# A change to a kernel

A Trainium2 kernel in Tile for eight cores. Each change is traced through the code before it is run; then its result is given, and at the end why.

## The inputs

From the reference program:

~~~python
kernel_name = 'mk_adj_preln_d2_adj_r2_3fe8db'
~~~

The reference program's inputs, by name, type and shape, before any split over the cores:

~~~text
x: bfloat16 [4096, 128]
adj: bfloat16 [4096, 4096]
L0_gnn_W_msg: bfloat16 [128, 128]
L0_gnn_b_msg: bfloat16 [128]
L0_gnn_W_ih: bfloat16 [384, 128]
L0_gnn_W_hh: bfloat16 [384, 128]
L0_gnn_b_ih: bfloat16 [384]
L0_gnn_b_hh: bfloat16 [384]
L1_gnn_beta: bfloat16 [1]
~~~

## The kernel

This version passes the check below.

~~~python
import re
import concourse.tile as tile
from concourse import mybir
BF = mybir.dt.bfloat16
F32 = mybir.dt.float32
ACTF = mybir.ActivationFunctionType
OP = mybir.AluOpType
ENG = mybir.EngineType
GROUPS = [list(range(8))]
CORES = ("core_a", "core_b", "hbm")
NEG = 1e9
N, D, T, R = 4096, 128, 4, 8
PW = 258
SAFE = 40.0
D_UNITS = [(0, 0), (0, 1), (1, 0), (1, 1), (1, 2), (3, 3)]
F_UNITS = [(0, 2), (0, 3), (1, 3), (2, 0), (2, 2), (2, 3), (3, 0), (3, 2)]
E_UNITS = [(t, q) for t in range(T) for q in range(T) if (t, q) not in D_UNITS + F_UNITS]
EF_UNITS = E_UNITS + F_UNITS
ORDER = """
    amax01 tr01@0 tr00@1 tr03@2 amax00 amax02 amax03 h_tr@3 amx0 tr02@4 ev03:ACT dg0:ACT ev02:ACT ev00:DVE xh
    ev01:DVE agg00@5 drow00 agg01 agg02 agg03 tr10@6 w_tr@2 tr11@1 aggc0:ACT h_cp w_cp amax11 ev10:DVE amb0@4 amax10
    agg10@0 msg0 tr13@3 ev11:ACT drow01 ambc0:DVE w_half amax13 relu0:ACT amax12 amx1 tr12@6 ev13:ACT gpre0 gate0
    dsub02:POOL tr20@2 rz0 ev12:ACT agg11 tr21@4 amax21 t1a0 w10:ACT v1a0 t1b0 nn0 ev20:ACT agg12 drow12 agg13
    wn0:POOL aggc1:ACT gpre1 v1b0:DVE amax22 msg1 amax23 dg1:DVE amax31 xn0:POOL ev21:ACT bst0 relu1:ACT tr22@1
    dsub03:POOL ev22:ACT tr23@5 bag0 gate1 amax20 agg20@3 amb1@6 pin00 uu0 sq0:ACT pwa0 agg21 rz1 ev23:ACT amax33
    pin10 agg22 tr32@2 w11:POOL amx2 pwb0 t1a1 agg23 drow11 v1a1 tr30@4 t1b1 n20:ACT nn1 v1b1:DVE tr31@0 ev32:DVE
    ambc1:ACT wn1:DVE amax30 xn1:POOL ntr0@1 aggc2:ACT msg2 gpre2 dg2:ACT bst1 ev30:ACT ncp0:DVE h20:POOL relu2:DVE
    snd0 bag1 tr33@5 gate2 pin01 ev31:ACT uu1 agg30@6 rz2 qcp0:DVE pwa1 ev33:ACT agg31 sq1:DVE pin11 w12:ACT t1a2
    v1a2 t1b2 pwb1 agg32 nn2 n21:ACT amb2@2 amax32 agg33 h21:DVE ntr1@1 wn2:DVE gpre3 amx3 v1b2:POOL xn2:DVE
    aggc3:ACT drow10 dg3:ACT ncp1:DVE bst2 snd1 ambc2:ACT bag2 msg3 pin02 oo0@4 relu3:ACT qcp1:ACT S001@3 uu2 pwa2
    sq2:DVE gate3 rz3 pin12 S000@0 amb3@5 t1a3 X001 oo1@1 S101@2 v1a3 w13:ACT pwb2 t1b3 ambc3:ACT S100@6 nn3 n22:DVE
    X000 ntr2@3 wn3:DVE O001 v1b3:POOL xn3:DVE h22:POOL S010@5 bst3 S110@0 ncp2:ACT qcp2:ACT snd2 bag3 pin03 uu3 X100
    S011@3 sq3:DVE pin13 X010 X101 S210@6 pwb3 dsub32:DVE X011 S111@5 O010 X110 O000 n23:DVE ntr3@2 dsub21:DVE pwa3
    S211@3 ncp3:ACT X210 S020@0 S121@2 S120@6 h23:POOL snd3 dsub13:DVE O011 qcp3:ACT X111 S311@5 drow33 X120
    dsub23:POOL O100 G020 dsub31:DVE X121 S021@6 dsub30:DVE X020 X311 O101 S031@2 G021 S331@0 X021 G031 S130@5 O110
    X211 S131@6 dsub22:POOL O120 X031 G130 S030@3 G131 X130 O020 X131 O111 S321@2 X331 G030 O121 O130 S300@5 dexp21
    O021 G321 G300 X030 S301@6 dsub20:POOL X300 G301 S310@0 O031 O131 S320@3 rc1 O030 S330@5 X301 fo1 S221@1 X310
    S200@6 so1 G320 X320 M210:POOL S230@0 rc0 fo0 X321 X330 G221 G200 O331 M211:POOL S220@4 O300 oo2@3 S201@2 G230
    so0 G220 dexp31 X221 X220 O330 O320 O301 wr1 X230 O321 O210 O211 G201 S231@5 X200 M310:DVE O220 G231 O221 O310
    M311:POOL O311 X201 X231 O230 O200 rc3 fo3 so3 O201 O231 rc2 fo2 so2 wr2 wr3
"""
def input_shard_spec():
    return {"x": (CORES, None), "adj": (CORES, None)}
class Plan:
    def __init__(self):
        self.items = {}
    def add(self, name, eng, dur, deps, fn=None, **kw):
        engs = eng if isinstance(eng, dict) else {eng: dur}
        self.items[name] = (next(iter(engs)), fn)
    def pool(self, name, bufs):
        pass
    def run(self):
        entries = [re.fullmatch(r"(\w+?)(?::([A-Z]+))?(?:@(\d))?", entry).groups() for entry in ORDER.split()]
        assert sorted(name for name, _, _ in entries) == sorted(n for n, (_, fn) in self.items.items() if fn)
        for name, eng, bank in entries:
            first, fn = self.items[name]
            self.bank = int(bank or 0)
            fn(eng or first)
def kernel(tc, ins, outs):
    nc = tc.nc
    out = outs[0]
    with (
        tc.sbuf_pool(name="const", bufs=1) as cp,
        tc.sbuf_pool(name="work", bufs=3) as wp,
        tc.sbuf_pool(name="prob", bufs=8) as pp,
        tc.psum_pool(name="pso", bufs=1) as po,
    ):
        hall = cp.tile([128, R, T * D], BF, name="hall")
        pieces = [cp.tile([128, R, PW], BF, name=f"piece{q}") for q in range(T)]
        oalls = [cp.tile([128, R, 2, D], BF, name=f"oall{q}") for q in range(T // 2)]
        banks = [po.tile([128, 512], F32, name=f"bank{k}") for k in range(7)]
        fold = cp.tile([64, R, 2, D], BF, name="fold")
        late = cp.tile([128, R, T * D], BF, name="late")
        with (
            tc.collective(replica_groups=GROUPS,
                          shared_outs=[hall[:]] + [p[:] for p in pieces] + [o[:] for o in oalls] + [late[:], fold[:]],
                          sems=11) as cc,
        ):
          with tc.manual_schedule(engines={ENG.PE, ENG.DVE, ENG.Activation, ENG.Pool, ENG.SP}):
            def send_all(k, dst, src):
                inc = cc.remote_dma_broadcast_einops(dst, src, remote_sem=cc.sems[k], repeat="R p f -> S p R f")
                cc.wait_inc(cc.sems[k], inc, acquire=[dst])
            xt = cp.tile([128, T, D], BF, name="xt")
            nc.sync.dma_start(out=xt[:, 0:3, :], in_=ins["x"][0:384].rearrange("(p t) d -> p t d", t=3))
            nc.scalar.dma_start(out=xt[:, 3, :], in_=ins["x"][384:512])
            A = cp.tile([128, T, N], BF, name="A")
            adj_v = ins["adj"][0:384].rearrange("(p t) j -> t p j", t=3)
            def load_a(t, c):
                return nc.sync.dma_start(out=A[:, t, c * 2048:(c + 1) * 2048],
                                         in_=(adj_v[t] if t < 3 else ins["adj"][384:512])[:, c * 2048:(c + 1) * 2048])
            load_a(0, 0)
            load_a(0, 1)
            ones = cp.tile([128, 128], BF, name="ones")
            nc.vector.memset(ones[:], 1.0)
            wst = cp.tile([128, 7, 128], BF, name="wst")
            epst = cp.tile([128, 1], F32, name="epst")
            nc.vector.memset(epst[:], 1e-5)
            warm = cp.tile([128, 2], F32, name="warm")
            nc.scalar.activation(warm[:, 0:1], epst[:], ACTF.Sqrt)
            ident = cp.tile([128, 128], BF, name="ident")
            nc.gpsimd.memset(ident[:], 0.0)
            nc.gpsimd.affine_select(out=ident[:], in_=ident[:], compare_op=OP.not_equal, fill=1.0,
                                    base=0, pattern=[[-1, 128]], channel_multiplier=1)
            brow = cp.tile([128, 512], BF, name="brow")
            nc.vector.memset(brow[:], 0.0)
            bmc = cp.tile([128, 1], BF, name="bmc")
            beta = cp.tile([128, 1], BF, name="beta")
            nc.gpsimd.dma_start(out=brow[0:1, 0:384], in_=ins["L0_gnn_b_ih"][:].unsqueeze(0))
            nc.gpsimd.dma_start(out=brow[0:1, 384:512], in_=ins["L0_gnn_b_hh"][256:384].unsqueeze(0))
            nc.gpsimd.dma_start(out=brow[1:2, 0:256], in_=ins["L0_gnn_b_hh"][0:256].unsqueeze(0))
            nc.gpsimd.dma_start(out=bmc[:], in_=ins["L0_gnn_b_msg"][:].unsqueeze(1))
            nc.gpsimd.dma_start(out=beta[:], in_=ins["L1_gnn_beta"][:].unsqueeze(0).to_broadcast([128, 1]))
            mhalf = cp.tile([128, 4], F32, name="mhalf")
            nc.vector.memset(mhalf[:], -0.5)
            send = [cp.tile([128, PW], BF, name=f"send{t}") for t in range(T)]
            for _ in range(9):
                nc.tensor.matmul(banks[5][:], ones[:], ones[:].unsqueeze(1).to_broadcast([128, 4, 128]),
                                 start=True, stop=True)
            st = cp.tile([128, T, 6], F32, name="st")
            mv = cp.tile([128, T, 2], F32, name="mv")
            for t in range(T):
                nc.vector.bn_stats(st[:, t, :], xt[:, t, :])
            for t in range(T):
                nc.vector.bn_aggr(mv[:, t, :], st[:, t, :])
            sd = cp.tile([128, T], F32, name="sd")
            rstd = cp.tile([128, T], F32, name="rstd")
            nc.scalar.activation(sd[:], mv[:, :, 1], ACTF.Sqrt, bias=epst[:])
            xc = cp.tile([128, T, D], BF, name="xc")
            for t in (0, 1, 2):
                nc.vector.tensor_scalar(xc[:, t, :], xt[:, t, :], mv[:, t, 0:1], 0.0, op0=OP.subtract, op1=OP.max)
            nc.vector.reciprocal(rstd[:], sd[:])
            nc.vector.tensor_scalar(xc[:, 3, :], xt[:, 3, :], mv[:, 3, 0:1], 0.0, op0=OP.subtract, op1=OP.max)
            h = cp.tile([128, T, D], BF, name="h")
            nc.scalar.mul(h[:, 0, :], xc[:, 0, :], rstd[:, 0:1])
            nc.vector.tensor_scalar_mul(h[:, 1, :], xc[:, 1, :], rstd[:, 1:2])
            send_all(0, hall[:, :, 0:2 * D], h[:, 0:2, :].rearrange("p t d -> p (t d)"))
            nc.scalar.mul(h[:, 3, :], xc[:, 3, :], rstd[:, 3:4])
            last_h = nc.vector.tensor_scalar_mul(h[:, 2, :], xc[:, 2, :], rstd[:, 2:3])
            nc.scalar.activation(warm[:, 1:2], epst[:], ACTF.Tanh)
            send_all(10, hall[:, :, 2 * D:], h[:, 2:4, :].rearrange("p t d -> p (t d)"))
            for t in range(1, T):
                for c in range(2):
                    if (t, c) == (1, 1):
                        nc.sync.dma_start(out=wst[:, 0, :], in_=ins["L0_gnn_W_msg"][:, :])
                        nc.sync.dma_start(out=wst[:, 1:4, :], in_=ins["L0_gnn_W_ih"].rearrange("(p g) d -> p g d", g=3))
                        nc.sync.dma_start(out=wst[:, 4:7, :], in_=ins["L0_gnn_W_hh"].rearrange("(p g) d -> p g d", g=3))
                    ld = load_a(t, c)
                    tc.add_manual_dep(ld.ins, last_h.ins.name,
                                      mybir.DependencyInfo(mybir.DependencyClass.Sync, mybir.DependencyReason.DATA),
                                      reason="send first")
            for t in range(T):
                nc.gpsimd.memset(send[t][:, 128:130], 1.0)
            xh = cp.tile([128, T, D], F32, name="xh")
            wT = cp.tile([128, 7 * 128], BF, name="wT")
            bmf = cp.tile([128, 1], F32, name="bmf")
            bsc = cp.tile([128, 1], F32, name="bsc")
            sqb = cp.tile([128, 1], F32, name="sqb")
            flag = cp.tile([128, 1], mybir.dt.int32, name="flag")
            hT = cp.tile([128, T, 128], BF, name="hT")
            AT = cp.tile([128, T, T, R, 128], BF, name="AT")
            Ar = A[:].rearrange("i t (r j) -> i t r j", r=R)
            A3 = Ar[:, :, :, 0:384].rearrange("i t r (p q) -> i t r q p", q=3)
            def block(t, r, q):
                return A3[:, t, r, q, :] if q < 3 else Ar[:, t, r, 384:512]
            x1 = cp.tile([128, T, D], F32, name="x1")
            qT = cp.tile([128, T, 128], BF, name="qT")
            am4 = cp.tile([128, T, 4], F32, name="am4")
            nam = cp.tile([128, T], F32, name="nam")
            Dr = cp.tile([128, len(D_UNITS), R, 128], BF, name="Dr")
            ET = cp.tile([128, len(EF_UNITS), R, 128], BF, name="ET")
            amB = cp.tile([128, T, 128], BF, name="amB")
            ob = cp.tile([128, T, D], BF, name="ob")
            rec = cp.tile([128, T], F32, name="rec")
            Ob = po.tile([128, 512], F32, name="Ob")
            O = [None, None, None, Ob[:, 0:129]]
            V = {}
            P = Plan()
            P.pool("tp", 4)
            P.pool("ch", 2)
            P.pool("P", 8)
            P.pool("EC", 3)
            P.pool("dT", 3)
            mm = lambda *a, **k: nc.tensor.matmul(*a, skip_group_check=True, **k)
            v, s, g_, pe = "DVE", "ACT", "POOL", "PE"
            def bank32():
                return banks[P.bank][:].rearrange("p (k i) -> p k i", k=4)
            def bank16():
                return banks[P.bank][:].bitcast(BF).rearrange("p (k i) -> p k i", k=8)
            def on(eng):
                return {v: nc.vector, g_: nc.gpsimd}[eng]
            def copy(eng, dst, src):
                if eng == v:
                    nc.vector.tensor_copy(dst, src)
                else:
                    nc.scalar.copy(dst, src)
            def w_tr(e):
                V["pw"] = bank16()
                for k in range(7):
                    nc.tensor.transpose(V["pw"][:, k, :], wst[:, k, :], ident[:])
            def w_cp(e):
                pw = V["pw"]
                copy(e, wT[:, 0:128], pw[:, 0, :])
                copy(e, wT[:, 128:512].rearrange("d (p g) -> d g p", g=3), pw[:, 1:4, :])
                copy(e, wT[:, 512:896].rearrange("d (p g) -> d g p", g=3), pw[:, 4:7, :])
            def w_half(e):
                nc.vector.tensor_scalar_mul(wT[:, 768:896], wT[:, 768:896], 0.5)
                nc.vector.tensor_scalar_mul(brow[0:1, 384:512], brow[0:1, 384:512], 0.5)
                nc.vector.tensor_scalar_mul(bsc[:], beta[:], 1.0 / NEG)
                nc.vector.tensor_mul(sqb[:], beta[:], beta[:])
                nc.vector.tensor_scalar(flag[:], sqb[:], SAFE * SAFE, None, op0=OP.is_gt)
                nc.vector.tensor_copy(bmf[:], bmc[:])
            def h_tr(e):
                V["ph"] = bank16()
                for t in range(T):
                    nc.tensor.transpose(V["ph"][:, t, :], h[:, t, :], ident[:])
            P.add("w_tr", pe, 0.46, [], w_tr, take="tp", release=11.1)
            P.add("w_cp", s, 0.9, ["w_tr"], w_cp, free=["w_tr"])
            P.add("w_half", v, 0.6, ["w_cp"], w_half, release=8.5)
            P.add("xh", v, 0.62, [], lambda e: nc.vector.scalar_tensor_tensor(
                xh[:], h[:], 0.5, xt[:], op0=OP.mult, op1=OP.add), release=5.2)
            P.add("h_tr", pe, 0.27, [], h_tr, take="tp", release=5.2)
            P.add("h_cp", v, 0.35, ["h_tr"], lambda e: copy(e, hT[:], V["ph"][:, 0:T, :]), free=["h_tr"])
            P.add("hall", "N0", 0.1, [], release=8.6)
            arrive = {(0, 0): 4.3, (0, 1): 5.6, (1, 0): 10.55, (1, 1): 12.9, (2, 0): 14.5, (2, 1): 16.1,
                      (3, 0): 17.7, (3, 1): 19.25}
            for (t, c), when in arrive.items():
                P.add(f"A{t}{c}", f"N{t}{c}", 0.1, [], release=when)
            def layer0(t):
                def tr(g):
                    def f(e):
                        ps = V["ps", t, g] = bank16()
                        for k in range(8):
                            nc.tensor.transpose(ps[:, k, :], block(t, g * 2 + k % 2, k // 2), ident[:])
                    return f
                def ev(g):
                    return lambda e: copy(e, AT[:, t, :, g * 2:g * 2 + 2, :],
                                          V["ps", t, g][:].rearrange("p (q r) i -> p q r i", q=T))
                def agg(g):
                    def f(e):
                        if g == 0:
                            V["ch", t] = banks[P.bank]
                        for k in range(8):
                            q, r = k // 2, g * 2 + k % 2
                            nc.tensor.matmul(V["ch", t][:, 0:128], hall[:, r, q * D:(q + 1) * D], AT[:, t, q, r, :],
                                             start=(g == 0 and k == 0), stop=(g == 3 and k == 7))
                    return f
                for g in range(4):
                    P.add(f"tr{t}{g}", pe, 0.53, [f"A{t}{g // 2}"], tr(g), take="tp")
                    P.add(f"ev{t}{g}", {v: 0.6, s: 0.9}, 0, [f"tr{t}{g}"], ev(g), free=[f"tr{t}{g}"])
                for g in range(4):
                    P.add(f"agg{t}{g}", pe, 0.53, [f"ev{t}{g}", "hall"] + ([f"agg{t}{g - 1}"] if g else []), agg(g),
                          take="tp" if g == 0 else None)
                def w(name, width=128, dt=F32):
                    if (name, t) not in V:
                        V[name, t] = wp.tile([128, width], dt, name=name, bufs=4)
                    return V[name, t]
                def step(name, eng, dur, deps, fn, **kw):
                    P.add(f"{name}{t}", eng, dur, [f"{d}{t}" if f"{d}{t}" in P.items else d for d in deps],
                          fn, **kw)
                def aggc(e):
                    copy(e, w("aggT", 128, BF)[:], V["ch", t][:, 0:128])
                def msg(e):
                    mm(V["ch", t][:, 0:128], wT[:, 0:128], w("aggT")[:], start=True, stop=True)
                def gpre(e):
                    mm(Ob[:], ones[:], brow[:], start=True, stop=False)
                    mm(Ob[:, 0:256], hT[:, t, :], wT[:, 512:768], start=False, stop=False)
                    mm(Ob[:, 384:512], hT[:, t, :], wT[:, 768:896], start=False, stop=True)
                def relu(e):
                    if e == s:
                        nc.scalar.activation(w("msgT", 128, BF)[:], V["ch", t][:, 0:128], ACTF.Relu, bias=bmf[:])
                    else:
                        nc.vector.tensor_scalar(w("msgT", 128, BF)[:], V["ch", t][:, 0:128], bmf[:], 0.0,
                                                op0=OP.add, op1=OP.max)
                def gate(e):
                    mm(Ob[:, 0:384], w("msgT")[:], wT[:, 128:512], start=False, stop=True)
                def rz(e):
                    nc.scalar.activation(w("rz", 256)[:], Ob[:, 0:256], ACTF.Tanh, scale=0.5)
                def t1a(e):
                    nc.vector.scalar_tensor_tensor(w("t1")[:], w("rz")[:, 0:128], 1.0, Ob[:, 384:512],
                                                   op0=OP.add, op1=OP.mult)
                def t1b(e):
                    nc.vector.tensor_add(w("t1")[:], w("t1")[:], Ob[:, 256:384])
                def nn(e):
                    nc.scalar.activation(w("nn")[:], w("t1")[:], ACTF.Tanh)
                def w1(e):
                    if e == s:
                        nc.scalar.activation(w("w1")[:], w("rz")[:, 128:256], ACTF.Copy, bias=0.5, scale=-0.5)
                    else:
                        on(e).tensor_scalar(w("w1")[:], w("rz")[:, 128:256], -0.5, 0.5, op0=OP.mult, op1=OP.add)
                def v1a(e):
                    nc.vector.scalar_tensor_tensor(w("v1")[:], w("rz")[:, 128:256], 0.5, h[:, t, :],
                                                   op0=OP.mult, op1=OP.mult)
                def v1b(e):
                    on(e).tensor_add(w("v1")[:], w("v1")[:], xh[:, t, :])
                def wn(e):
                    on(e).tensor_mul(w("w1")[:], w("w1")[:], w("nn")[:])
                def xn(e):
                    on(e).tensor_add(x1[:, t, :], w("w1")[:], w("v1")[:])
                def bst(e):
                    nc.vector.bn_stats(w("st2", 6)[:], x1[:, t, :])
                def bag(e):
                    nc.vector.bn_aggr(w("mv2", 2)[:], w("st2")[:])
                def uu(e):
                    nc.vector.tensor_scalar(w("u")[:], x1[:, t, :], w("mv2")[:, 0:1], 0.0, op0=OP.subtract, op1=OP.max)
                def pin0(e):
                    nc.vector.tensor_scalar_add(w("pin", 2)[:, 0:1], w("mv2")[:, 1:2], 1e-5)
                def pwa(e):
                    nc.gpsimd.tensor_tensor(w("pout", 1)[:], w("pin")[:, 0:1], mhalf[:, 0:1], op=OP.pow)
                def sq(e):
                    if e == v:
                        nc.vector.scalar_tensor_tensor(w("usq")[:], w("u")[:], 1.0, w("u")[:], op0=OP.mult, op1=OP.mult,
                                                       accum_out=w("su", 1)[:])
                    else:
                        nc.scalar.activation(w("usq")[:], w("u")[:], ACTF.Square, accum_out=w("su", 1)[:])
                def pin1(e):
                    nc.vector.scalar_tensor_tensor(w("pin")[:, 1:2], w("pin")[:, 0:1], 1e-7, w("su")[:],
                                                   op0=OP.mult, op1=OP.add)
                def pwb(e):
                    nc.gpsimd.tensor_tensor(w("poun", 1)[:], w("pin")[:, 1:2], mhalf[:, 0:1], op=OP.pow)
                def n2(e):
                    if e == s:
                        nc.scalar.mul(w("n2", 128, BF)[:], w("u")[:], w("poun")[:])
                    else:
                        nc.vector.tensor_scalar_mul(w("n2", 128, BF)[:], w("u")[:], w("poun")[:])
                def h2(e):
                    if e == v:
                        nc.vector.tensor_scalar_mul(send[t][:, 0:128], w("u")[:], w("pout")[:])
                    elif e == g_:
                        nc.gpsimd.tensor_scalar(send[t][:, 0:128], w("u")[:], w("pout")[:], 0.0, op0=OP.mult, op1=OP.add)
                    else:
                        nc.scalar.mul(send[t][:, 0:128], w("u")[:], w("pout")[:])
                def ntr(e):
                    V["pn", t] = bank16()
                    nc.tensor.transpose(V["pn", t][:, 0, :], w("n2")[:], ident[:])
                def ncp(e):
                    copy(e, send[t][:, 130:258], V["pn", t][:, 0, :])
                def qcp(e):
                    if e == s:
                        nc.scalar.mul(qT[:, t, :], send[t][:, 130:258], bsc[:])
                    else:
                        nc.vector.tensor_scalar_mul(qT[:, t, :], send[t][:, 130:258], bsc[:])
                def snd(e):
                    send_all(1 + t, pieces[t][:], send[t][:])
                C = 2.0
                step("aggc", {s: 0.16, v: 0.2}, 0, [f"agg{t}3"], aggc, bias=C)
                step("msg", pe, 0.07, ["aggc", "w_cp"], msg, bias=C)
                step("gpre", pe, 0.48, ["h_cp", "w_half", f"agg{t}3"] + ([f"t1b{t - 1}"] if t else []), gpre, bias=C)
                step("relu", {v: 0.26, s: 0.25}, 0, ["msg", "w_half"], relu, bias=C, free=[f"agg{t}0"])
                step("gate", pe, 0.2, ["relu", "gpre"], gate, bias=C)
                step("rz", s, 0.26, ["gate"], rz, bias=C)
                step("t1a", v, 0.2, ["rz"], t1a, bias=C)
                step("t1b", v, 0.2, ["t1a"], t1b, bias=C)
                step("nn", s, 0.2, ["t1b"], nn, bias=C)
                step("w1", {v: 0.135, g_: 0.26, s: 0.2}, 0, ["rz"], w1, bias=C)
                step("v1a", v, 0.2, ["rz"], v1a, bias=C)
                step("v1b", {v: 0.2, g_: 0.41}, 0, ["v1a", "xh"], v1b, bias=C)
                step("wn", {v: 0.2, g_: 0.41}, 0, ["w1", "nn"], wn, bias=C)
                step("xn", {v: 0.2, g_: 0.41}, 0, ["wn", "v1b"], xn, bias=C)
                step("bst", v, 0.2, ["xn"], bst, bias=C)
                step("bag", v, 0.08, ["bst"], bag, bias=C)
                step("uu", v, 0.2, ["bag"], uu, bias=C)
                step("pin0", v, 0.07, ["bag"], pin0, bias=C)
                step("pwa", g_, 0.5, ["pin0"], pwa, bias=C)
                step("sq", {v: 0.22, s: 0.3}, 0, ["uu"], sq, bias=C)
                step("pin1", v, 0.07, ["pin0", "sq"], pin1, bias=C)
                step("pwb", g_, 0.5, ["pin1"], pwb, bias=C)
                step("n2", {v: 0.2, s: 0.29}, 0, ["pwb"], n2, bias=C)
                step("h2", {v: 0.2, s: 0.29, g_: 0.34}, 0, ["pwa", "uu"], h2, bias=C)
                step("ntr", pe, 0.07, ["n2"], ntr, take="tp", bias=C)
                step("ncp", {s: 0.16, v: 0.2}, 0, ["ntr"], ncp, free=[f"ntr{t}"], bias=C)
                step("qcp", {v: 0.16, s: 0.29}, 0, ["ncp"], qcp, bias=C)
                step("snd", g_, 0.3, ["h2", "ncp"], snd, bias=C)
                step("xfer", "Q", 1.47, ["snd"], None, release=18.3)
                step("got", f"N{t}", 0.35, ["xfer"], None)
                def amax(c):
                    def f(e):
                        junk = wp.tile([128, 1024], BF, name="junk", bufs=1)
                        nc.vector.tensor_scalar(junk[:], A[:, t, c * 1024:(c + 1) * 1024], -1.0, None,
                                                op0=OP.mult, op1=OP.min, accum_out=am4[:, t, c:c + 1])
                    return f
                def amx(e):
                    nc.vector.tensor_reduce(nam[:, t:t + 1], am4[:, t, :], op=OP.min, axis=mybir.AxisListType.X)
                def dg(e):
                    if e == s:
                        nc.scalar.mul(w("dg", 128, BF)[:], ident[:], nam[:, t:t + 1])
                    else:
                        nc.vector.tensor_scalar_mul(w("dg", 128, BF)[:], ident[:], nam[:, t:t + 1])
                def amb(e):
                    V["pb", t] = banks[P.bank]
                    nc.tensor.matmul(V["pb", t][:, 0:128], ones[:], w("dg")[:], start=True, stop=True)
                def ambc(e):
                    copy(e, amB[:, t, :], V["pb", t][:, 0:128])
                for c in range(4):
                    P.add(f"amax{t}{c}", v, 0.6, [f"A{t}{c // 2}"], amax(c))
                step("amx", v, 0.1, [f"amax{t}{c}" for c in range(4)], amx)
                step("dg", {v: 0.16, s: 0.29}, 0, ["amx"], dg)
                step("amb", pe, 0.07, ["dg"], amb, take="tp")
                step("ambc", {s: 0.16, v: 0.2}, 0, ["amb"], ambc, free=[f"amb{t}"])
            for t in range(T):
                layer0(t)
            cnt = [0] * T
            def unit(t, q):
                is_d, is_f = (t, q) in D_UNITS, (t, q) in F_UNITS
                def drow(e):
                    nc.gpsimd.tensor_scalar(Dr[:, D_UNITS.index((t, q)), :, :], block(t, slice(0, R), q), 1.0, nam[:, t:t + 1],
                                            op0=OP.mult, op1=OP.add)
                def dsub(e):
                    if is_f:
                        dst = ET[:, EF_UNITS.index((t, q)), :, :]
                    else:
                        V["dT", t, q] = wp.tile([128, R, 128], BF, name="dT", bufs=4)
                        dst = V["dT", t, q][:]
                    on(e).tensor_add(dst, AT[:, t, q, :, :],
                                         amB[:, t, :].unsqueeze(1).to_broadcast([128, R, 128]))
                def dexp(e):
                    nc.scalar.activation(ET[:, EF_UNITS.index((t, q)), :, :], V["dT", t, q][:], ACTF.Exp, scale=NEG)
                def smm(half):
                    def f(e):
                        S = V["S", t, q, half] = bank32()
                        for k in range(4):
                            r = half * 4 + k
                            nc.tensor.matmul(S[:, k, :], pieces[q][:, r, 130:258], qT[:, t, :],
                                             start=True, stop=not is_d)
                            if is_d:
                                nc.tensor.matmul(S[:, k, :], Dr[:, D_UNITS.index((t, q)), r, :], ident[:],
                                                 start=False, stop=True)
                    return f
                def ex(half):
                    def f(e):
                        S = V["S", t, q, half]
                        if is_f:
                            V["P", t, q, half] = pp.tile([128, 4, 128], BF, name="P")
                            nc.scalar.activation(V["P", t, q, half][:], S[:], ACTF.Exp, scale=NEG)
                        elif is_d:
                            V["P", t, q, half] = pp.tile([128, 4, 128], BF, name="P")
                            nc.scalar.activation(V["P", t, q, half][:], S[:], ACTF.Exp, scale=NEG)
                        else:
                            V["EC", t, q, half] = wp.tile([128, 4, 128], BF, name="EC", bufs=6)
                            nc.scalar.activation(V["EC", t, q, half][:], S[:], ACTF.Exp, scale=NEG)
                    return f
                def fadd(half):
                    def f(e):
                        nc.vector.tensor_add(V["S", t, q, half][:], V["S", t, q, half][:],
                                             ET[:, EF_UNITS.index((t, q)), half * 4:half * 4 + 4, :])
                    return f
                def pm(half):
                    def f(e):
                        V["P", t, q, half] = pp.tile([128, 4, 128], BF, name="P")
                        on(e).tensor_mul(V["P", t, q, half][:], V["EC", t, q, half][:],
                                             ET[:, EF_UNITS.index((t, q)), half * 4:half * 4 + 4, :])
                    return f
                def omm(half):
                    def f(e):
                        for k in range(4):
                            mm(O[t], V["P", t, q, half][:, k, :], pieces[q][:, half * 4 + k, 0:129],
                               start=(cnt[t] == 0), stop=(cnt[t] == 31))
                            cnt[t] += 1
                    return f
                u = f"{t}{q}"
                B = (T - t) * 0.6 + (T - q) * 0.1
                if is_d:
                    P.add(f"drow{u}", g_, 1.1, [f"amx{t}"], drow)
                elif is_f:
                    P.add(f"dsub{u}", {v: 0.6, g_: 2.07}, 0, [f"ambc{t}"] + [f"ev{t}{g}" for g in range(4)], dsub)
                else:
                    P.add(f"dsub{u}", {v: 0.6, g_: 2.07}, 0, [f"ambc{t}"] + [f"ev{t}{g}" for g in range(4)], dsub, take="dT")
                    P.add(f"dexp{u}", s, 0.95, [f"dsub{u}"], dexp, free=[f"dsub{u}"])
                for half in range(2):
                    x = f"{u}{half}"
                    P.add(f"S{x}", pe, 0.53 if is_d else 0.265, [f"qcp{t}", f"got{q}"] + ([f"drow{u}"] if is_d else []),
                          smm(half), take="tp", bias=B)
                    if is_f:
                        P.add(f"G{x}", v, 0.62, [f"S{x}", f"dsub{u}"], fadd(half), free=[f"S{x}"])
                        P.add(f"X{x}", s, 0.5, [f"G{x}"], ex(half), take="P")
                        P.add(f"O{x}", pe, 0.27, [f"X{x}", "t1b3" if t == 3 else f"oo{t}"], omm(half), free=[f"X{x}"])
                    elif is_d:
                        P.add(f"X{x}", s, 0.48, [f"S{x}"], ex(half), take="P", free=[f"S{x}"], bias=B)
                        P.add(f"O{x}", pe, 0.27, [f"X{x}", "t1b3" if t == 3 else f"oo{t}"], omm(half),
                              free=[f"X{x}"], bias=B)
                    else:
                        P.add(f"X{x}", s, 0.48, [f"S{x}"], ex(half), take="EC", free=[f"S{x}"], bias=B)
                        P.add(f"M{x}", {v: 0.34, g_: 1.11}, 0, [f"X{x}", f"dexp{u}"], pm(half), take="P", free=[f"X{x}"], bias=B)
                        P.add(f"O{x}", pe, 0.27, [f"M{x}", "t1b3" if t == 3 else f"oo{t}"], omm(half),
                              free=[f"M{x}"], bias=B)
            for t in range(T):
                for q in range(T):
                    unit(t, q)
            out_r = out.rearrange("(r i) d -> r i d", r=R)
            out_3 = out_r[:, 0:384, :].rearrange("r (p t) d -> p r t d", t=3)
            def fin(t):
                def oo(e):
                    O[t] = banks[P.bank][:, 0:129]
                def rc(e):
                    nc.vector.reciprocal(rec[:, t:t + 1], O[t][:, 128:129])
                def fo(e):
                    nc.vector.scalar_tensor_tensor(ob[:, t, :], O[t][:, 0:128], rec[:, t:t + 1], x1[:, t, :],
                                                   op0=OP.mult, op1=OP.add)
                def so(e):
                    if t < 3:
                        send_all(5 + t, oalls[t // 2][:, :, t % 2, :], ob[:, t, :])
                    else:
                        half = ob[:, t, :].rearrange("(a w) d -> w a d", w=2)
                        for k in range(2):
                            inc = cc.remote_dma_broadcast_einops(fold[:, :, k, :], half[k], remote_sem=cc.sems[8],
                                                                 repeat="R p f -> S p R f")
                        cc.wait_inc(cc.sems[8], 2 * inc, acquire=[fold[:]])
                def wr(e):
                    if t == 3:
                        nc.sync.dma_start(out=out_r[:, 384:512, :].rearrange("r (a w) d -> a r w d", w=2), in_=fold[:])
                    elif t == 2:
                        nc.sync.dma_start(out=out_3[:, :, 2, :], in_=oalls[1][:, :, 0, :])
                    else:
                        nc.sync.dma_start(out=out_3[:, :, 0:2, :], in_=oalls[0][:])
                if t < 3:
                    P.add(f"oo{t}", f"V{t}", 0.0, [f"qcp{t}"], oo, take="tp")
                P.add(f"rc{t}", v, 0.08, [f"O{t}{q}{k}" for q in range(T) for k in range(2)], rc)
                P.add(f"fo{t}", v, 0.26, [f"rc{t}"], fo, free=[f"oo{t}"] if t < 3 else [])
                P.add(f"so{t}", g_, 0.3, [f"fo{t}"], so)
                P.add(f"xo{t}", "Q", 0.73, [f"so{t}"], None)
                if t:
                    P.add(f"wr{t}", "SP", 0.9, [f"xo{t}"] + ([f"xo{t - 1}"] if t == 1 else []), wr)
                    P.add(f"wq{t}", "Q", 0.76 if t == 3 else 1.5, [f"wr{t}"], None)
                    P.add(f"wz{t}", f"NZ{t}", 1.4, [f"wq{t}"], None)
            for t in range(T):
                fin(t)
            P.run()
          big = nc.values_load(flag[0:1, 0:1], min_val=0, max_val=1)
          with tc.If(big != 0):
            raw = AT[:].rearrange("p t q r i -> p (t q r i)")
            M = raw[:, 0:8192].bitcast(F32).rearrange("p (q r i) -> p q r i", q=T, r=R)
            Pr = raw[:, 8192:12288].rearrange("p (q r i) -> p q r i", q=T, r=R)
            PT = raw[:, 12288:16384].rearrange("p (q r i) -> p q r i", q=T, r=R)
            acc = banks[6][:, 0:129]
            mx = cp.tile([128, 1], F32, name="mx")
            for t in range(T):
                for q in range(T):
                    for half in range(2):
                        S = banks[2 * half + q % 2][:].rearrange("p (k i) -> p k i", k=4)
                        for k in range(4):
                            nc.tensor.matmul(S[:, k, :], qT[:, t, :], pieces[q][:, half * 4 + k, 130:258],
                                             start=True, stop=True)
                        nc.vector.scalar_tensor_tensor(M[:, q, half * 4:half * 4 + 4, :],
                                                       block(t, slice(half * 4, half * 4 + 4), q), nam[:, t:t + 1], S[:],
                                                       op0=OP.add, op1=OP.add)
                nc.vector.tensor_reduce(mx[:], raw[:, 0:8192].bitcast(F32), op=OP.max, axis=mybir.AxisListType.X)
                nc.vector.tensor_scalar_mul(mx[:], mx[:], -NEG)
                nc.scalar.activation(Pr, M, ACTF.Exp, bias=mx[:], scale=NEG)
                for q in range(T):
                    ps = banks[4 + q % 2][:].bitcast(BF).rearrange("p (k i) -> p k i", k=8)
                    for r in range(R):
                        nc.tensor.transpose(ps[:, r, :], Pr[:, q, r, :], ident[:])
                    nc.vector.tensor_copy(PT[:, q, :, :], ps[:])
                    for r in range(R):
                        mm(acc, PT[:, q, r, :], pieces[q][:, r, 0:129], start=(q + r == 0), stop=(q + r == T + R - 2))
                nc.vector.reciprocal(rec[:, t:t + 1], acc[:, 128:129])
                nc.vector.scalar_tensor_tensor(ob[:, t, :], acc[:, 0:128], rec[:, t:t + 1], x1[:, t, :],
                                               op0=OP.mult, op1=OP.add)
            send_all(9, late[:], ob[:].rearrange("p t d -> p (t d)"))
            late_v = late[:].rearrange("p r (t d) -> p r t d", t=T)
            nc.sync.dma_start(out=out_3, in_=late_v[:, :, 0:3, :])
            nc.sync.dma_start(out=out_r[:, 384:512, :].rearrange("r p d -> p r d"), in_=late_v[:, :, 3, :])
~~~

## The check

Each version is built for the chip and then run in the instruction-level simulator with its race detector on. The run must end, and the outputs must be finite and agree with the reference within bounds. A version can fail by a data race, a semaphore race, a deadlock, NaN or inf, wrong values, a read of memory that it has not written, or a refusal by the build. The simulator fills memory that was never written with NaN and refuses most reads of bytes that still belong to an earlier tile. Tile gives a tile its slot at its first write; tiles of one tag take their slots in the order in which the code first writes them, while other ready work may be reordered; a deadlock over slots is found when the kernel is built.

## Change 1, to the kernel above

~~~diff
--- before.py
+++ after.py
@@ -96,7 +96,7 @@
             epst = cp.tile([128, 1], F32, name="epst")
             nc.vector.memset(epst[:], 1e-5)
             warm = cp.tile([128, 2], F32, name="warm")
-            nc.scalar.activation(warm[:, 0:1], epst[:], ACTF.Sqrt)
+            nc.scalar.activation(warm[:, 0:1], epst[:], ACTF.Tanh)
             ident = cp.tile([128, 128], BF, name="ident")
             nc.gpsimd.memset(ident[:], 0.0)
             nc.gpsimd.affine_select(out=ident[:], in_=ident[:], compare_op=OP.not_equal, fill=1.0,
@@ -118,26 +118,33 @@
                                  start=True, stop=True)
             st = cp.tile([128, T, 6], F32, name="st")
             mv = cp.tile([128, T, 2], F32, name="mv")
-            for t in range(T):
-                nc.vector.bn_stats(st[:, t, :], xt[:, t, :])
-            for t in range(T):
-                nc.vector.bn_aggr(mv[:, t, :], st[:, t, :])
-            sd = cp.tile([128, T], F32, name="sd")
             rstd = cp.tile([128, T], F32, name="rstd")
-            nc.scalar.activation(sd[:], mv[:, :, 1], ACTF.Sqrt, bias=epst[:])
             xc = cp.tile([128, T, D], BF, name="xc")
-            for t in (0, 1, 2):
+            h = cp.tile([128, T, D], BF, name="h")
+            def stats(t0):
+                for t in (t0, t0 + 1):
+                    nc.vector.bn_stats(st[:, t, :], xt[:, t, :])
+                for t in (t0, t0 + 1):
+                    nc.vector.bn_aggr(mv[:, t, :], st[:, t, :])
+                nc.gpsimd.tensor_scalar(rstd[:, t0:t0 + 2], mv[:, t0:t0 + 2, 1], 1e-5, -0.5, op0=OP.add, op1=OP.pow)
+            def centre(t):
                 nc.vector.tensor_scalar(xc[:, t, :], xt[:, t, :], mv[:, t, 0:1], 0.0, op0=OP.subtract, op1=OP.max)
-            nc.vector.reciprocal(rstd[:], sd[:])
-            nc.vector.tensor_scalar(xc[:, 3, :], xt[:, 3, :], mv[:, 3, 0:1], 0.0, op0=OP.subtract, op1=OP.max)
-            h = cp.tile([128, T, D], BF, name="h")
-            nc.scalar.mul(h[:, 0, :], xc[:, 0, :], rstd[:, 0:1])
-            nc.vector.tensor_scalar_mul(h[:, 1, :], xc[:, 1, :], rstd[:, 1:2])
-            send_all(0, hall[:, :, 0:2 * D], h[:, 0:2, :].rearrange("p t d -> p (t d)"))
-            nc.scalar.mul(h[:, 3, :], xc[:, 3, :], rstd[:, 3:4])
-            last_h = nc.vector.tensor_scalar_mul(h[:, 2, :], xc[:, 2, :], rstd[:, 2:3])
-            nc.scalar.activation(warm[:, 1:2], epst[:], ACTF.Tanh)
-            send_all(10, hall[:, :, 2 * D:], h[:, 2:4, :].rearrange("p t d -> p (t d)"))
+            def scale(t):
+                return nc.vector.tensor_scalar_mul(h[:, t, :], xc[:, t, :], rstd[:, t:t + 1])
+            def send_h(t0):
+                send_all(5 * t0, hall[:, :, t0 * D:(t0 + 2) * D], h[:, t0:t0 + 2, :].rearrange("p t d -> p (t d)"))
+            stats(0)
+            centre(0)
+            centre(1)
+            scale(0)
+            scale(1)
+            stats(2)
+            send_h(0)
+            centre(2)
+            centre(3)
+            scale(2)
+            last_h = scale(3)
+            send_h(2)
             for t in range(1, T):
                 for c in range(2):
                     if (t, c) == (1, 1):
~~~

### Trace

1. The hunks in order.
 - Hunk 1: `warm[:, 0:1]` is produced by a `Tanh` instead of a `Sqrt`; same operand `epst`.
 - Hunk 2a: tile `sd` and the ScalarE `Sqrt` that filled it go, as does the DVE `reciprocal` into `rstd`. A Pool `tensor_scalar` (add, pow) writes `rstd[:, t0:t0 + 2]` from `mv[:, t0:t0 + 2, 1]`, called for t0 = 0 and 2.
 - Hunk 2b: statistics, centring and scaling become `stats`, `centre`, `scale`. All four `h` rows are scaled on DVE, where rows 0 and 3 were on ScalarE.
 - Hunk 2c: the sends become `send_h(0)` and `send_h(2)`, with semaphore index `5 * t0`. `last_h` becomes `scale(3)`.
 - Hunk 2d: the second warm-up into `warm[:, 1:2]` goes.
 - No PSUM bank is touched.

2. Warm-up. `warm` is [128, 2] F32; column 1 now has no writer. Does anything read it? The printed kernel names `warm` only at its allocation and at the activation, so no unwritten byte is consumed. `epst` is written by `nc.vector.memset(epst[:], 1e-5)` before the activation reads it. A function missing from the active table set would give silent garbage, but the Trainium skill's page "ScalarE: Activation LUTs" states that the back end puts a load before every activation needing one. Later `Tanh`, `Relu`, `Exp` and `Square` do not rely on this line for correctness.

3. Loops of `stats`. For t0 = 0: `bn_stats` writes `st[:, 0, :]` and `st[:, 1, :]`, `bn_aggr` writes `mv[:, 0, :]` and `mv[:, 1, :]`, then Pool reads `mv[:, 0:2, 1]`, shape [128, 2] with step 2, and writes `rstd[:, 0:2]`, shape [128, 2]. For t0 = 2: rows 2 and 3, then `rstd[:, 2:4]`. Every column 0..3 of `rstd` has one writer, and both come before their readers: `scale(0)`, `scale(1)` after `stats(0)`; `scale(2)`, `scale(3)` after `stats(2)`. `xt` rows 0..2 come from the sync load and row 3 from the scalar load, both earlier in the text.

4. Is the new Pool operand legal? `mv` and `rstd` come from `cp`, an SBUF pool, so the ban on GpSimd touching PSUM is not met. All are F32, element aligned, on 128 partitions starting at 0. The form `gpsimd.tensor_scalar` with two immediates and two operators already stands in `drow`, `w1` and `h2` (one scalar being a pointer in two of them). `OP.pow` on Pool already stands in `pwa` and `pwb`, as `tensor_tensor` against `mhalf`. What is not printed anywhere is pow as the second operator of a Pool `tensor_scalar`; the Trainium skill does not say whether it is admitted. The printed parts show the engine having the operator and the instruction form separately; a refusal of the combination remains a residual risk rather than something a line shows.

5. Value. Before: sqrt(var + 1e-5), then its reciprocal. Now: (var + 1e-5) to the power -0.5, op0 first and op1 second. These are the same number. Variance is nonnegative, so the base is at least about 1e-5 and positive: no NaN and no infinity. The sign and constant match `mhalf` = -0.5 in the second normalisation.

6. Centring and scaling. `centre(t)` writes `xc[:, t, :]` for t = 0, 1, 2, 3, each before `scale(t)`. `scale` writes `h[:, t, :]` in BF from `xc[:, t, :]` and `rstd[:, t:t + 1]`, the same product as the ScalarE `mul` it replaces. Row 3 uses column 3 and row 0 column 0; no index shifts. All of `h` is defined before `h_tr`, `xh` and `v1a` read it.

7. Could the fixed order now cycle? DVE: aggr 0, 1; centre 0, 1; scale 0 (waits for the first Pool pow); scale 1; stats of 2, 3; centre 2, 3; scale 2 (waits for the second pow); scale 3. Pool: ident work, DMA starts, pow for 0..1, pow for 2..3, first send, second send. The first pow waits only for aggr 0 and 1, which precede `scale(0)`. The second waits for aggr 2 and 3, which follow `scale(1)`, already freed by the first pow. Even a whole-tile dependency on `rstd`, making pow 2 wait for `scale(1)`, points backward. If the sends go on Pool, as the `snd` entry declares, `send_h(0)` after the second pow merely starts later. Every edge goes forward in program order.

8. Cross-engine ordering. The Pool write of `rstd` and the DVE reads are on tracked tiles, and dependencies get generated semaphores. The lost ScalarE hops (aggr to `Sqrt` to `reciprocal`) guarded only `sd` and `rstd`; the DVE-to-Pool-to-DVE pair takes their place. DVE reading its own `mv` as a pointer scalar in `centre` right after `bn_aggr` is a same-engine read-after-write, for which the skill's VectorE page demands a semaphore or an intervening op; this is again a tracked read-after-write on tile `mv`, the kind Tile synchronises. Two Pool pows write disjoint columns and read disjoint rows.

9. Sends. `send_h(0)`: semaphore 0, `hall[:, :, 0:256]`, source `h[:, 0:2, :]` flattened to 256. `send_h(2)`: `5 * 2` = 10, `hall[:, :, 256:512]`, `h[:, 2:4, :]`. Does index 10 collide? Others are 1..4, 5..7, 8 and 9, and `sems=11` admits 10. Destinations are the same 512 columns, split as before. `send_h(0)` comes after `scale(0)` and `scale(1)`; `send_h(2)` after `scale(3)`.

10. `last_h`. `ld.ins` now depends on `scale(3)`, a DVE instruction with a return value, as the earlier `scale(2)` was. Nothing before `scale(3)` reads an A chunk loaded in that loop, so the added dependency cannot loop back.

11. Names. `scale`, `stats`, `centre` and `send_h` shadow nothing used later: `scale=` elsewhere is a keyword, and the list `send` is separate. No remaining line names `sd`. Space shrinks.

12. Weighing. No race, cycle, unwritten read or wrong index appears. The riskiest new access is the Pool pow into `rstd`. Its data order is closed by `scale` reading the same tracked tile, and its legality is supported by the Pool pow in `pwa` and the Pool `tensor_scalar` in `h2`. A build refusal of the combined form is the main alternative. The version is expected to pass.

Verdict before the run: it passes the check (chance of passing: 80 in 100).

### Result

The version was refused by the build.

~~~text
AssertionError: tensor_scalar on nc.gpsimd: op0=add and op1=pow must each be one of bypass, add, subtract, mult, max, min, is_equal, is_gt, is_ge, is_le, is_lt, the Pool engine's TENSOR_SCALAR op set (neuron-cc: NCC_IXCG966 "Instruction engine check failed (Pool)"; a bit-vector op pair is a Vector-engine-only form there, NCC_IBIR766). not_equal and the bit-vector ops run on nc.vector.tensor_scalar; divide, pow, mod and abs_max on neither engine's tensor_scalar
~~~

## Trying a fix

Step 4 names the risk: `stats` gives Pool `tensor_scalar` the pair op0=add, op1=pow, and the message refuses it, since pow is outside that engine's set. DVE `tensor_scalar` has no pow either. The form in `pin0` and `pwa` supplies both: DVE add, then Pool `tensor_tensor` pow against `mhalf`.

~~~diff
--- before.py
+++ after.py
@@ -127,5 +127,6 @@
                 for t in (t0, t0 + 1):
                     nc.vector.bn_aggr(mv[:, t, :], st[:, t, :])
-                nc.gpsimd.tensor_scalar(rstd[:, t0:t0 + 2], mv[:, t0:t0 + 2, 1], 1e-5, -0.5, op0=OP.add, op1=OP.pow)
+                nc.vector.tensor_scalar_add(rstd[:, t0:t0 + 2], mv[:, t0:t0 + 2, 1], 1e-5)
+                nc.gpsimd.tensor_tensor(rstd[:, t0:t0 + 2], rstd[:, t0:t0 + 2], mhalf[:, t0:t0 + 2], op=OP.pow)
             def centre(t):
                 nc.vector.tensor_scalar(xc[:, t, :], xt[:, t, :], mv[:, t, 0:1], 0.0, op0=OP.subtract, op1=OP.max)
~~~

The add is an admitted DVE operator, and the Pool pow has the form of `pwa`. `mhalf` is [128, 4], so columns 0:2 and 2:4 exist and hold -0.5 before `stats` runs. Each pow waits for its add and precedes its `scale` calls, so no cycle arises. Both steps write `rstd` in place on matching elements, and no tile is added. The remaining risk is a later fault that the build refusal hid; the traced sends and indices show none. Chance of passing: 92 in 100.

The patched version passed the check.

The run confirms that the split form builds and that the whole patched version stays within the bounds; it was not run on a chip. The patch cures the fault and keeps the change, giving up the single fused instruction for one more DVE instruction per `stats` call. One wording in the forecast is false: "Both steps write `rstd` in place". The add reads `mv`; only the pow is in place.

## Why change 1 failed

The rule that decides the case comes from the assertion: both operators of a `tensor_scalar` on `nc.gpsimd` must belong to that instruction's own list, whatever the engine admits in another instruction. It checks operators alone, so shapes, memories and ordering play no part. Before the change a ScalarE `Sqrt` and a DVE `reciprocal` formed `rstd`, so no `tensor_scalar` carried a power.

On a chip. The build refuses this version, so no program exists and nothing reaches a chip.

The trace in hindsight. Step 4 went wrong in its weighing. It reached the right instruction and kept a refusal as a residual risk, but still assumed it likely that an operator proven in one form and a form proven with other operators would combine. The passing code offered a hint against that. Both Pool powers, `pwa` and `pwb`, use `tensor_tensor` against a [128, 1] column of `mhalf`, a tile filled with a constant, and `pin0` adds 1e-5 in a separate Vector instruction. Every printed Pool `tensor_scalar` of the passing kernel (`drow`, `h2` and `w1` when given to Pool) uses only `mult` and `add`. This hints at the limit without proving it; the list itself comes from the message. Step 12 repeated the assumption, calling legality "supported by the Pool pow in `pwa` and the Pool `tensor_scalar` in `h2`".

Step 4's parenthesis rightly grants that two of its three forms carry a pointer scalar: they are `drow` and `h2`, so only `w1` has two immediates.

To carry over. When a change writes a `tensor_scalar` on Pool, fused or moved there, check each operator against the set allowed for that instruction on that engine. `pow` passing in a Pool `tensor_tensor` does not make it legal in `tensor_scalar`.
